# A change to a kernel

A Trainium2 kernel in raw Bass. Each change is traced through the code before it is run; then its result is given, and at the end why.

## The inputs

From the reference program:

~~~python
kernel_name = 'mk_adaln_ffn_d1_seqx_r8_f71a4a'
_drawn_inputs = setup_inputs
def setup_inputs(seed: int=0):
    np.random.seed(seed)
    _w = jnp.asarray
    def _rec_inputs():
        import jax
        import jax.numpy as jnp
        _rk = jax.random.key(seed)
        x = -8.015e-05 + 0.9999 * jax.random.normal(jax.random.fold_in(_rk, 1), (128, 32, 256), jnp.float32)
        _lenS = 32 - jax.random.randint(jax.random.fold_in(_rk, 7), (128,), 0, max(1, 32 // 4) + 1, jnp.int32)
        _lenS2 = 32 - jax.random.randint(jax.random.fold_in(_rk, 8), (128,), 0, max(1, 32 // 4) + 1, jnp.int32)
        cond_1024 = 0.00191187 + 0.999416 * jax.random.normal(jax.random.fold_in(_rk, 11), (128, 128), jnp.float32)
        return (x, cond_1024)
    x, cond_1024 = _rec_inputs()
    def _L0_cond_setup():
        import jax, jax.numpy as jnp
        import numpy as np
        B, N, V_DIM, Q_DIM = (32, 100, 256, 128)
        key = jax.random.key(seed)
        k1, k2, k3, k4 = jax.random.split(key, 4)
        v = jax.random.normal(k1, (B, N, V_DIM), dtype=jnp.float32)
        q = jax.random.normal(k2, (B, Q_DIM), dtype=jnp.float32)
        W3 = jax.random.normal(k3, (Q_DIM, V_DIM), dtype=jnp.float32) * (1.0 / np.sqrt(Q_DIM))
        b3 = jnp.zeros((V_DIM,), dtype=jnp.float32)
        W2 = jax.random.normal(k4, (V_DIM, V_DIM), dtype=jnp.float32) * (1.0 / np.sqrt(V_DIM))
        b2 = jnp.zeros((V_DIM,), dtype=jnp.float32)
        return {'v': v, 'q': q, 'W3': W3, 'b3': b3, 'W2': W2, 'b2': b2}
    _L0_cond_all = _L0_cond_setup()
    _L0_cond_in = {k: v for k, v in _L0_cond_all.items() if k in ('W3', 'b3', 'W2', 'b2')}
    del _L0_cond_all
    def _L0_ffn_setup():
        import jax, jax.numpy as jnp
        import numpy as np
        D_MODEL = 256
        HIDDEN = int(2 * D_MODEL * 4 / 3)
        def ternary_quant(w):
            s = jnp.mean(jnp.abs(w))
            q = jnp.clip(jnp.round(w / s), -1.0, 1.0) * s
            return w + jax.lax.stop_gradient(q - w)
        key = jax.random.key(seed)
        k0, k1, k2, k3 = jax.random.split(key, 4)
        x = jax.random.normal(k0, (4, 512, D_MODEL), dtype=jnp.float32)
        std_in = 1.0 / np.sqrt(D_MODEL)
        std_h = 1.0 / np.sqrt(HIDDEN)
        w1 = jax.random.uniform(k1, (HIDDEN, D_MODEL), jnp.float32, -std_in, std_in)
        w3 = jax.random.uniform(k2, (HIDDEN, D_MODEL), jnp.float32, -std_in, std_in)
        w2 = jax.random.uniform(k3, (D_MODEL, HIDDEN), jnp.float32, -std_h, std_h)
        return {'x': x, 'w1': w1, 'w3': w3, 'w2': w2}
    _L0_ffn_all = _L0_ffn_setup()
    _L0_ffn_in = {k: v for k, v in _L0_ffn_all.items() if k in ('w1', 'w3', 'w2')}
    del _L0_ffn_all
    return {'x': x, 'cond_1024': cond_1024, 'L0_cond_W3': _L0_cond_in['W3'], 'L0_cond_b3': _L0_cond_in['b3'], 'L0_cond_W2': _L0_cond_in['W2'], 'L0_cond_b2': _L0_cond_in['b2'], 'L0_ffn_w1': _L0_ffn_in['w1'], 'L0_ffn_w3': _L0_ffn_in['w3'], 'L0_ffn_w2': _L0_ffn_in['w2']}
def setup_inputs(seed=0):
    import zlib
    import numpy as np
    out = dict(_drawn_inputs(seed))
    spreads = {'L0_cond_b3': (0.0, 0.1), 'L0_cond_b2': (0.0, 0.8)}
    factors = {}
    for name, (base, spread) in spreads.items():
        noise = np.random.default_rng([zlib.crc32(name.encode()), seed]).standard_normal(out[name].shape)
        drawn = base * np.exp(spread * noise) if base else spread * noise
        out[name] = jnp.asarray(drawn.astype(out[name].dtype))
    for name, factor in factors.items():
        out[name] = (out[name] * factor).astype(out[name].dtype)
    return out
~~~

## The kernel

This version passes the check below.

~~~python
from contextlib import ExitStack
import concourse.bass as bass
from concourse import mybir
F32 = mybir.dt.float32
F32R = mybir.dt.float32r
BF16 = mybir.dt.bfloat16
ALU = mybir.AluOpType
ACT = mybir.ActivationFunctionType
AX = mybir.AxisListType
P = 128
WARM_UP = 5
BANK = 512
def adaln_ternary_ffn_kernel(nc, x, cond, W3, b3, W2, b2, w1, w3, w2, out):
    B, S, D = x.shape
    Q = cond.shape[1]
    H = w1.shape[0]
    DC = D // P
    HC = H // P
    HR = H - HC * P
    HR2 = 64
    RM = HR2 + HR
    W2_HALF = (HC + 1) // 2
    STEPS = HC + 1
    PARTS = [range(0, 2), range(2, STEPS)]
    LOADED = STEPS // 2
    GT = BANK
    NG = B * S // GT
    TT = GT // P
    HALVES = 2
    NH = NG * HALVES
    HT = GT // HALVES
    HB = HT // S
    HTT = TT // HALVES
    AHEAD = 2
    EARLY = AHEAD * HALVES
    SUMMED = (1, 2)
    NCT = 4
    SUM_AT = range(STEPS + 2, (NG - 1) * STEPS, STEPS)
    FIRST_OUT = 5
    TURNED = range(NG - 1)
    NC = 4
    BT = 32
    QB = P // BT
    HTB = HT // BT
    W_COUNT = float(H * D)
    assert B == P and Q == P and HR <= HR2 and RM <= P and NG == 8 and HT % S == 0 and DC == 2 and STEPS == 6 and EARLY == 4 and S == BT and len(SUM_AT) == NG - AHEAD
    x_v = x.rearrange("b s d -> (b s) d").rearrange("(g t p) d -> g p t d", t=TT, p=P)
    x_b = x.rearrange("b s d -> (b s) d").rearrange("(n b t) (c q e) -> n q t c b e", b=HTB, t=BT, c=DC, e=BT)
    out_b = out.rearrange("b s d -> (b s) d").rearrange("(g b t) (c q e) -> g q t c b e", b=GT // BT, t=BT, c=DC, e=BT)
    out_v = out.rearrange("b s d -> (b s) d").rearrange("(g t p) d -> g p t d", t=TT, p=P)
    with ExitStack() as ctx:
        def sb(name, shape, dt):
            return ctx.enter_context(nc.sbuf_tensor(name, shape, dt))
        def sem(name):
            return ctx.enter_context(nc.semaphore(name))
        cond_sb = sb("cond_sb", [P, Q], F32)
        b_rows = sb("b_rows", [2 * DC, P], F32)
        condT = sb("condT", [P, B], F32)
        b_cols = sb("b_cols", [P, 2 * DC], F32)
        b3_col = [b_cols[:, c:c + 1] for c in range(DC)]
        b2_col = [b_cols[:, DC + c:DC + c + 1] for c in range(DC)]
        W3_sb = sb("W3_sb", [P, D], F32)
        W2_sb = sb("W2_sb", [P, DC, D], F32)
        qT = sb("qT", [P, NH, DC, HB], F32)
        w1_sb = sb("w1_sb", [P, STEPS, D], F32)
        w3_sb = sb("w3_sb", [P, STEPS, D], F32)
        w2_sb = sb("w2_sb", [P, DC, H], F32)
        w1_t = sb("w1_t", [P, STEPS, D], BF16)
        w3_t = sb("w3_t", [P, STEPS, D], BF16)
        w2_t = sb("w2_t", [P, DC, H], BF16)
        abs_sums = sb("abs_sums", [P, 3, 2], F32)
        scales = sb("scales", [P, 3], F32)
        limits = sb("limits", [P, 3], F32)
        inverse = sb("inverse", [P, 3], F32)
        checked = sb("checked", [P, 3], F32)
        out_scale = sb("out_scale", [P, 1], F32)
        T13 = sb("T13", [P, DC, 2 * HC * P + 2 * HR2], F32R)
        T2 = sb("T2", [P, STEPS, D], F32R)
        ident = sb("ident", [P, P], F32)
        ident16 = sb("ident16", [P, P], BF16)
        ones = sb("ones", [P, P], F32)
        mix = sb("mix", [P, P], F32)
        warm = sb("warm", [P, 1], F32)
        xo = sb("xo", [P, AHEAD + 1, TT, D], F32)
        sizes = [sb(f"size{k}", [P, n], F32) for k, n in enumerate((STEPS * D, STEPS * D, DC * H))]
        xb = sb("xb", [P, NH, DC, HT], F32)
        turned = sb("turned", [P, 2, DC, GT], F32)
        xT = sb("xT", [P, 2, DC, HT], F32)
        vsum = sb("vsum", [P, 2, DC * HB], F32)
        y = sb("y", [P, 2, DC, HT], F32)
        x1 = sb("x1", [P, 2, DC, HT], F32)
        ct = sb("ct", [P, NCT, DC, HT], F32)
        c_hi = sb("c_hi", [P, NC, DC, GT], F32R)
        c_lo = sb("c_lo", [P, NC, DC, GT], F32R)
        silu = sb("silu", [P, 2, GT], F32)
        gf = sb("gf", [P, 3, GT], F32)
        g_hi = [sb(f"g_hi{j}", [P, GT], F32R) for j in range(HC)]
        g_lo = [sb(f"g_lo{j}", [P, GT], F32R) for j in range(HC)]
        g_rest = sb("g_rest", [P, GT], F32R)
        bank = ctx.enter_context(nc.psum_tensor("bank", [P, 8, BANK], F32))
        h1 = [bank[:, 2 * s, :] for s in range(2)]
        h3 = [bank[:, 2 * s + 1, :] for s in range(2)]
        o = [bank[:, 4 + b, :].rearrange("p (t d) -> p t d", t=2) for b in range(TT // 2)]
        o_turned = [bank[:, 4 + c, :] for c in range(DC)]
        o_last = bank[:, 6, 0:D]
        condT_ps = bank[:, 4, 0:B]
        b_cols_ps = bank[:, 3, 0:2 * DC]
        qT_ps = bank[:, 5, 0:DC * B].rearrange("p (c b) -> p c b", c=DC)
        sums_ps = [bank[:, b, 0:2] for b in (4, 5, 7)]
        w13_ps = [[bank[:, 2 + k + 2 * part, :].bitcast(BF16)[:, 0:DC * len(PARTS[part]) * P]
                   .rearrange("p (c n) -> p c n", c=DC) for part in range(2)] for k in range(2)]
        w2_ps = [bank[:, 4 + b, :].bitcast(BF16) for b in range(2)]
        def mixed_of(n):
            return bank[:, (6, 0, 2, 0)[n], :]
        def z_of(n):
            b = (7, 1, 7, 6)[n] if n < EARLY else (7, 6)[n % 2]
            return bank[:, b, :].rearrange("p (c n) -> p c n", c=DC)
        got_cond, got_W3, got_W2, got_b = sem("got_cond"), sem("got_W3"), sem("got_W2"), sem("got_b")
        got_w1, got_w3 = [[sem(f"got_w{k}_{part}") for part in range(2)] for k in (1, 3)]
        got_w2 = sem("got_w2")
        got_first = [sem(f"got_first{t}") for t in range(HTT)]
        got_half = [sem(f"got_half{n}") for n in range(1, EARLY)]
        got_blocks = [sem(f"got_blocks{n}") for n in range(NH)]
        got_group = sem("got_group")
        stored = sem("stored")
        turned_stored = [sem(f"turned_stored{s}") for s in range(2)]
        added = sem("added")
        const_ready = sem("const_ready")
        zeroed = sem("zeroed")
        mix_ready = sem("mix_ready")
        first_part_done = sem("first_part_done")
        condT_done, condT_copied = sem("condT_done"), sem("condT_copied")
        b_cols_done, b_cols_copied = sem("b_cols_done"), sem("b_cols_copied")
        q_done, q_ready = sem("q_done"), sem("q_ready")
        abs_done, sums_done, limit_done = sem("abs_done"), sem("sums_done"), sem("limit_done")
        scale_step = sem("scale_step")
        first_abs_done = sem("first_abs_done")
        ternary_done = [sem(f"ternary_done{k}") for k in range(3)]
        checked_done = sem("checked_done")
        first_hi_done, early_hi_done, early_lo_done = sem("first_hi_done"), sem("early_hi_done"), sem("early_lo_done")
        wT_done = sem("wT_done")
        part_done = [sem("w1_part_done"), sem("w3_part_done")]
        T1_copied, T3_copied, T2_copied = sem("T1_copied"), sem("T3_copied"), sem("T2_copied")
        mixed_done, xT_done, vsum_done, y_done, x1_done = sem("mixed_done"), sem("xT_done"), sem("vsum_done"), sem("y_done"), sem("x1_done")
        z_done, relu_done, c_hi_done, c_lo_done = sem("z_done"), sem("relu_done"), sem("c_hi_done"), sem("c_lo_done")
        h1_done, h3_done = sem("h1_done"), sem("h3_done")
        silu_done, g_done, g_hi_done, g_lo_done = sem("silu_done"), sem("g_done"), sem("g_hi_done"), sem("g_lo_done")
        o_done = [sem(f"o_done{b}") for b in range(2)]
        o_free = [sem(f"o_free{b}") for b in range(2)]
        block = ctx.enter_context(nc.Block())
        def by_batch(ap):
            return ap.rearrange("p (b s) -> p b s", s=S)
        def flat(ap):
            return ap.rearrange("p c n -> p (c n)")
        def over_sequence(ap):
            return ap.unsqueeze(2).broadcast_to([P, DC * HB, S])
        def half_of(tensor, n):
            return tensor[:, n // HALVES % NC, :, n % HALVES * HT:(n % HALVES + 1) * HT]
        def kept(g):
            return xo[:, min(g, AHEAD)]
        def rows_of(j):
            return slice(0, P) if j < HC else slice(0, HR)
        def summed_at(m):
            return (SUM_AT.index(m) + AHEAD) * HALVES if m in SUM_AT else None
        @block.sync
        def _(sp):
            for free in o_free:
                sp.sem_inc(free, 1)
            def load_half(n):
                g, h = n // HALVES, n % HALVES
                sp.dma_start(kept(g)[:, h * HTT:(h + 1) * HTT], x_v[g, :, h * HTT:(h + 1) * HTT]).then_inc(got_half[n - 1], 16)
            def load_w13(w_sb, w, got):
                cut = LOADED * P
                sp.dma_start(w_sb[:, 0:LOADED, :], w[0:cut, :].rearrange("(j p) d -> p j d", p=P)).then_inc(got[0], 16)
                sp.dma_start(w_sb[:, LOADED:HC, :], w[cut:HC * P, :].rearrange("(j p) d -> p j d", p=P)).then_inc(got[1], 16)
                sp.dma_start(w_sb[0:HR, HC, :], w[HC * P:H, :]).then_inc(got[1], 16)
            sp.dma_start(kept(0)[:, 0], x_v[0, :, 0]).then_inc(got_first[0], 16)
            sp.dma_start(W3_sb[:], W3).then_inc(got_W3, 16)
            sp.dma_start(kept(0)[:, 1], x_v[0, :, 1]).then_inc(got_first[1], 16)
            load_half(1)
            sp.dma_start(W2_sb[:], W2.rearrange("(c p) n -> p c n", p=P)).then_inc(got_W2, 16)
            load_half(2)
            sp.wait_ge(zeroed, 2)
            load_w13(w1_sb, w1, got_w1)
            load_half(3)
            load_w13(w3_sb, w3, got_w3)
            sp.dma_start(w2_sb[:], w2.rearrange("(c p) h -> p c h", p=P)).then_inc(got_w2, 16)
            def load_blocks(n):
                for q in range(QB):
                    sp.dma_start(xb[q * BT:(q + 1) * BT, n].rearrange("t c (b e) -> t c b e", e=BT), x_b[n, q]
                                 ).then_inc(got_blocks[n], 16)
            for n in [*range(EARLY, EARLY + 3 * HALVES), *range(EARLY), *range(EARLY + 3 * HALVES, NH)]:
                load_blocks(n)
            sp.dma_start(kept(NG - 1), x_v[NG - 1]).then_inc(got_group, 16)
            for g in TURNED:
                sp.wait_ge(added, DC * (g + 1))
                for q in range(QB):
                    sp.dma_start(out_b[g, q], turned[q * BT:(q + 1) * BT, g % 2].rearrange("t c (b e) -> t c b e", e=BT)
                                 ).then_inc(turned_stored[g % 2], 16)
            for b, t0, t1, n in ((0, 0, 2, 1), (1, 2, 3, 1), (1, 3, 4, 2)):
                sp.wait_ge(o_free[b], NG + n)
                sp.dma_start(out_v[NG - 1, :, t0:t1], kept(NG - 1)[:, t0:t1]).then_inc(stored, 16)
            sp.wait_ge(stored, 16 * (TT // 2 + 1))
            for s in range(2):
                sp.wait_ge(turned_stored[s], 16 * QB * len(TURNED[s::2]))
        @block.gpsimd
        def _(pool):
            nc.gpsimd.memset(ident[:], 0.0).then_inc(const_ready, 1)
            pool.wait_ge(const_ready, 1)
            nc.gpsimd.affine_select(out=ident[:], in_=ident[:], compare_op=ALU.not_equal, fill=1.0, base=0,
                                    pattern=[[-1, P]], channel_multiplier=1).then_inc(const_ready, 1)
            nc.gpsimd.memset(w1_sb[:, HC, :], 0.0).then_inc(zeroed, 1)
            nc.gpsimd.memset(w3_sb[:, HC, :], 0.0).then_inc(zeroed, 1)
            pool.wait_ge(const_ready, 2)
            nc.gpsimd.tensor_copy(ident16[:], ident[:]).then_inc(const_ready, 1)
            nc.gpsimd.memset(ones[:], 1.0).then_inc(const_ready, 1)
            nc.gpsimd.memset(T2[:, HC, :].bitcast(F32), 0.0).then_inc(zeroed, 1)
            nc.gpsimd.memset(g_rest[:].bitcast(F32), 0.0).then_inc(zeroed, 1)
            def scale_by_q(n):
                pool.wait_ge(y_done, n - EARLY + 1 + len(SUMMED))
                pool.wait_ge(z_done, n - 1)
                nc.gpsimd.tensor_tensor(by_batch(flat(x1[:, n % 2])), by_batch(flat(y[:, n % 2])),
                                        over_sequence(flat(qT[:, n])), ALU.mult).then_inc(x1_done, 1)
            def lo_of_c(n):
                pool.wait_ge(c_hi_done, n - EARLY + 1)
                nc.gpsimd.tensor_tensor(half_of(c_lo, n), ct[:, n % NCT], half_of(c_hi, n).bitcast(F32),
                                        ALU.subtract).then_inc(c_lo_done, 1)
            for n in range(HALVES):
                pool.wait_ge(relu_done, DC * (n + 1))
                nc.gpsimd.tensor_copy(half_of(c_hi, n), ct[:, n % NCT]).then_inc(first_hi_done, 1)
            pool.wait_ge(early_lo_done, 1)
            pool.wait_ge(x1_done, EARLY)
            for n in range(1, EARLY):
                if n < HALVES:
                    pool.wait_ge(first_hi_done, n + 1)
                else:
                    pool.wait_ge(early_hi_done, n - HALVES + 1)
                nc.gpsimd.tensor_tensor(half_of(c_lo, n), ct[:, n % NCT], half_of(c_hi, n).bitcast(F32),
                                        ALU.subtract).then_inc(early_lo_done, 1)
            def add_x(g):
                for c in range(DC):
                    pool.wait_ge(o_free[c], g + 2)
                    for h in range(HALVES):
                        pool.wait_ge(got_blocks[g * HALVES + h], 16 * QB)
                    there = turned[:, g % 2, c].rearrange("p (h n) -> p h n", h=HALVES)
                    nc.gpsimd.tensor_tensor(there, there, xb[:, g * HALVES:(g + 1) * HALVES, c], ALU.add).then_inc(added, 1)
            for n in range(EARLY, NH, HALVES):
                for i in range(HALVES):
                    scale_by_q(n + i)
                if n // HALVES > AHEAD:
                    add_x(n // HALVES - AHEAD)
                for i in range(HALVES):
                    lo_of_c(n + i)
            add_x(TURNED[-1])
        @block.scalar
        def _(act):
            act.dma_start(cond_sb[:], cond).then_inc(got_cond, 16)
            act.dma_start(b_rows[0:DC, :], b3.rearrange("(c p) -> c p", p=P)).then_inc(got_b, 16)
            act.dma_start(b_rows[DC:2 * DC, :], b2.rearrange("(c p) -> c p", p=P)).then_inc(got_b, 16)
            act.wait_ge(const_ready, 2)
            nc.scalar.activation(warm[:], ident[:, 0:1], ACT.Silu)
            act.wait_ge(condT_done, 1)
            nc.scalar.copy(condT[:], condT_ps).then_inc(condT_copied, 1)
            act.wait_ge(b_cols_copied, 1)
            def relu(n):
                act.wait_ge(z_done, n + 1)
                if n >= NCT + EARLY:
                    act.wait_ge(c_lo_done, n - NCT - EARLY + 1)
                elif n >= NCT:
                    act.wait_ge(early_lo_done, n - NCT + 1)
                for c in range(DC):
                    nc.scalar.activation(ct[:, n % NCT, c, :], z_of(n)[:, c, :], ACT.Relu, bias=b2_col[c]
                                         ).then_inc(relu_done, 1)
            def hi_of_c(n):
                act.wait_ge(relu_done, DC * (n + 1))
                nc.scalar.copy(half_of(c_hi, n), ct[:, n % NCT]).then_inc(c_hi_done, 1)
            def abs_sum(k, w_sb, part, got, count):
                act.wait_ge(got, count)
                flat_w = w_sb[:].rearrange("p a b -> p (a b)")
                half = LOADED * D if k < 2 else H
                cols = slice(part * half, (part + 1) * half)
                nc.scalar.activation(sizes[k][:, cols], flat_w[:, cols], ACT.Abs,
                                     accum_out=abs_sums[:, k, part:part + 1]).then_inc(abs_done, 1)
            def signs_of_T13(k, part, copied):
                act.wait_ge(part_done[k], part + 1)
                first, whole = PARTS[part][0], len(PARTS[part]) - part
                nc.scalar.activation(T13[:, :, (k * HC + first) * P:(k * HC + first + whole) * P],
                                     w13_ps[k][part][:, :, 0:whole * P], ACT.Sign).then_inc(copied, 1)
                if part:
                    rest = 2 * HC * P + k * HR2
                    nc.scalar.activation(T13[:, :, rest:rest + HR2], w13_ps[k][part][:, :, whole * P:whole * P + HR2],
                                         ACT.Sign).then_inc(copied, 1)
            def signs_of_T2():
                act.wait_ge(wT_done, 1)
                act.wait_ge(zeroed, 4)
                nc.scalar.activation(T2[:, 0:W2_HALF, :],
                                     w2_ps[0][:, 0:W2_HALF * D].rearrange("p (j d) -> p j d", d=D), ACT.Sign
                                     ).then_inc(T2_copied, 1)
            def signs_of_T2_end():
                nc.scalar.activation(T2[:, W2_HALF:HC, :],
                                     w2_ps[1][:, 0:(HC - W2_HALF) * D].rearrange("p (j d) -> p j d", d=D), ACT.Sign
                                     ).then_inc(T2_copied, 1)
                for row in (0, HR2):
                    nc.scalar.activation(T2[row:row + HR, HC, :],
                                         w2_ps[1][0:HR, (HC - W2_HALF) * D:(STEPS - W2_HALF) * D], ACT.Sign
                                         ).then_inc(T2_copied, 1)
            relu(0)
            abs_sum(0, w1_sb, 0, got_w1[0], 16)
            abs_sum(0, w1_sb, 1, got_w1[1], 32)
            relu(1)
            abs_sum(1, w3_sb, 0, got_w3[0], 16)
            abs_sum(1, w3_sb, 1, got_w3[1], 32)
            signs_of_T13(0, 0, T1_copied)
            relu(2)
            signs_of_T13(1, 0, T3_copied)
            abs_sum(2, w2_sb, 1, got_w2, 16)
            def silu_step(m):
                j = m % STEPS
                r = rows_of(j)
                act.wait_ge(h1_done, m + 1)
                if m >= 2:
                    act.wait_ge(g_done, m - 1)
                nc.scalar.activation(silu[r, m % 2, :], h1[j % 2][r], ACT.Silu, scale=checked[r, 0:1]
                                     ).then_inc(silu_done, 1)
            def hi_step(m):
                j = m % STEPS
                act.wait_ge(g_done, m + 1)
                hi = g_hi[j][:] if j < HC else g_rest[0:HR, :]
                nc.scalar.copy(hi, gf[rows_of(j), m % 3, :]).then_inc(g_hi_done, 1)
            act.wait_ge(checked_done, 1)
            silu_step(0)
            relu(3)
            signs_of_T13(0, 1, T1_copied)
            signs_of_T13(1, 1, T3_copied)
            for m in range(NG * STEPS):
                n = summed_at(m)
                if n is not None:
                    hi_step(m)
                    for i in range(HALVES):
                        relu(n + i)
                        hi_of_c(n + i)
                if m + 1 < NG * STEPS:
                    silu_step(m + 1)
                if n is None:
                    hi_step(m)
                if m == 1:
                    signs_of_T2()
                if m == 2:
                    signs_of_T2_end()
        @block.tensor
        def _(pe):
            def mix_x(n):
                if n:
                    pe.wait_ge(got_half[n - 1], 16)
                if n == 3:
                    pe.wait_ge(x1_done, 2)
                if n == 2:
                    pe.wait_ge(b_cols_done, 1)
                mixed = mixed_of(n)
                for t in range(HTT):
                    if n == 0 and t == 1:
                        transpose_b()
                        project_q()
                    if n == 0:
                        pe.wait_ge(got_first[t], 16)
                    for c in range(DC):
                        there = mixed[:, c * HT + t * P:c * HT + (t + 1) * P]
                        rows = kept(n // HALVES)[:, n % HALVES * HTT + t, c * P:(c + 1) * P]
                        if n in SUMMED:
                            last = pe.transpose(there, rows, ident[:])
                        else:
                            last = pe.matmul(there, rows, mix[:], start=True, stop=True)
                last.then_inc(mixed_done, 1)
            def project_q():
                pe.wait_ge(got_W3, 16)
                pe.wait_ge(condT_copied, 1)
                for c in range(DC):
                    pe.matmul(qT_ps[:, c, :], W3_sb[:, c * P:(c + 1) * P], condT[:], start=True, stop=True
                              ).then_inc(q_done, 1)
            def transpose_b():
                pe.wait_ge(got_b, 16 * 2)
                pe.transpose(b_cols_ps, b_rows[:], ident[0:2 * DC, 0:2 * DC]).then_inc(b_cols_done, 1)
            def project_by_parts(n):
                z = z_of(n)
                for k in range(DC):
                    if k:
                        pe.wait_ge(x1_done, n + 1)
                    else:
                        pe.wait_ge(first_part_done, n + 1)
                    for c in range(DC):
                        last = pe.matmul(z[:, c, :], W2_sb[:, k, c * P:(c + 1) * P], x1[:, n % 2, k, :],
                                         start=(k == 0 and c == 0), stop=(k == DC - 1), skip_group_check=True)
                last.then_inc(z_done, 1)
            def project_c(n):
                pe.wait_ge(x1_done, n + 1)
                if n >= EARLY:
                    pe.wait_ge(relu_done, DC * (n - n % HALVES))
                elif n == 2:
                    pe.wait_ge(relu_done, DC)
                z = z_of(n)
                for c in range(DC):
                    for k in range(DC):
                        last = pe.matmul(z[:, c, :], W2_sb[:, k, c * P:(c + 1) * P], x1[:, n % 2, k, :],
                                         start=(k == 0), stop=(k == DC - 1))
                last.then_inc(z_done, 1)
            def sum_partitions(k):
                if k == 2:
                    pe.wait_ge(first_abs_done, 1)
                pe.wait_ge(abs_done, (2, 4, 5)[k])
                pe.matmul(sums_ps[k], ones[:], abs_sums[:, k, :], start=True, stop=True).then_inc(sums_done, 1)
            def transpose_w13(k, part, w_t):
                pe.wait_ge(ternary_done[k], part + 1)
                for c in range(DC):
                    for i, j in enumerate(PARTS[part]):
                        last = pe.transpose(w13_ps[k][part][:, c, i * P:(i + 1) * P], w_t[:, j, c * P:(c + 1) * P],
                                            ident16[:])
                last.then_inc(part_done[k], 1)
            def transpose_w2():
                pe.wait_ge(ternary_done[2], 1)
                pe.wait_ge(T3_copied, 3)
                for j in range(STEPS):
                    rows = P if j < HC else HR
                    for c in range(DC):
                        col = (j % W2_HALF) * D + c * P
                        last = pe.transpose(w2_ps[j // W2_HALF][0:rows, col:col + P], w2_t[:, c, j * P:j * P + rows],
                                            ident16[:])
                last.then_inc(wT_done, 1)
            filler = nc.const_aps.tensor(1.0, [P, BANK], BF16)
            for _ in range(WARM_UP):
                pe.matmul(bank[:, 7, :], filler[:, 0:P], filler, start=True, stop=True)
            pe.wait_ge(const_ready, 2)
            pe.wait_ge(got_cond, 16)
            pe.transpose(condT_ps, cond_sb[:], ident[:]).then_inc(condT_done, 1)
            def keep_busy(n):
                for _ in range(n):
                    pe.matmul(bank[:, 7, 0:P], filler[:, 0:P], filler[:, 0:P], start=True, stop=True)
            keep_busy(2)
            pe.wait_ge(mix_ready, 6)
            mix_x(0)
            keep_busy(3)
            mix_x(1)
            pe.wait_ge(got_W2, 16)
            project_by_parts(0)
            mix_x(2)
            project_by_parts(1)
            mix_x(3)
            pe.wait_ge(const_ready, 4)
            sum_partitions(0)
            project_c(2)
            pe.wait_ge(x1_done, EARLY - 1)
            transpose_w13(0, 0, w1_t)
            pe.wait_ge(q_ready, DC)
            sum_partitions(1)
            project_c(3)
            transpose_w13(1, 0, w3_t)
            def hidden_product(m, dst, col, done):
                g, j = m // STEPS, m % STEPS
                w = P if j < HC else RM
                passes = [(k, part) for k in range(DC) for part in (c_hi, c_lo)]
                for i, (k, part) in enumerate(passes):
                    last = pe.matmul(dst[j % 2][0:w, :], T13[:, k, col:col + w], part[:, g % NC, k, :],
                                     start=(i == 0), stop=(i == len(passes) - 1))
                last.then_inc(done, 1)
            def h1_step(m):
                j = m % STEPS
                g = m // STEPS
                if j == 0 and g < AHEAD:
                    pe.wait_ge(early_lo_done, HALVES * (g + 1))
                elif j == 0:
                    pe.wait_ge(c_lo_done, HALVES * (g - AHEAD + 1))
                if m >= 2:
                    pe.wait_ge(g_done, m - 1)
                hidden_product(m, h1, (j if j < HC else 2 * HC) * P, h1_done)
            def h3_step(m):
                hidden_product(m, h3, (HC + m % STEPS) * P, h3_done)
            def output_share(m, b, tiles):
                g, j = m // STEPS, m % STEPS
                pe.wait_ge(g_lo_done, m + 1)
                parts = [(g_hi[j], P), (g_lo[j], P)] if j < HC else [(g_rest, RM)]
                if j == 0:
                    pe.wait_ge(o_free[b], g + 1)
                for i, (part, rows) in enumerate(parts):
                    for n, (t, out_ps) in enumerate(tiles.items()):
                        last = pe.matmul(out_ps, part[0:rows, t * P:(t + 1) * P], T2[0:rows, j, :],
                                         start=(j == 0 and i == 0 and n == 0), stop=(j == HC),
                                         skip_group_check=True)
                if j == HC:
                    last.then_inc(o_done[b], 1)
            def turned_step(m):
                g, j = m // STEPS, m % STEPS
                pe.wait_ge(g_lo_done, m + 1)
                parts = [(g_hi[j], P), (g_lo[j], P)] if j < HC else [(g_rest, RM)]
                if m == 0:
                    pe.wait_ge(T2_copied, 4)
                for c in range(DC):
                    if j == 0:
                        pe.wait_ge(o_free[c], g + 1)
                    for i, (part, rows) in enumerate(parts):
                        last = pe.matmul(o_turned[c], T2[0:rows, j, c * P:(c + 1) * P], part[0:rows, :],
                                         start=(j == 0 and i == 0), stop=(j == HC))
                    if j == HC:
                        last.then_inc(o_done[c], 1)
            def output_step(m):
                if m // STEPS in TURNED:
                    turned_step(m)
                    return
                for b in range(TT // 2):
                    output_share(m, b, {2 * b + t: o[b][:, t, :] for t in range(2)})
            pe.wait_ge(x1_done, EARLY)
            pe.wait_ge(T1_copied, 1)
            h1_step(0)
            pe.wait_ge(relu_done, DC * HALVES)
            pe.wait_ge(T3_copied, 1)
            h3_step(0)
            transpose_w13(0, 1, w1_t)
            h1_step(1)
            transpose_w13(1, 1, w3_t)
            pe.wait_ge(relu_done, DC * (EARLY - 1))
            sum_partitions(2)
            h3_step(1)
            LAST = (NG - 1) * STEPS
            for m in range(NG * STEPS):
                j = m % STEPS
                if m >= 2:
                    if m == 2:
                        pe.wait_ge(T1_copied, 3)
                    h1_step(m)
                    if m == 2:
                        pe.wait_ge(T3_copied, 3)
                    if j < HC:
                        h3_step(m)
                if m == 2:
                    transpose_w2()
                n = summed_at(m)
                if n is not None:
                    project_c(n)
                    project_c(n + 1)
                ready = m - 2
                if FIRST_OUT <= m < LAST + 2 and (ready % STEPS != 0 or n is not None):
                    if m == FIRST_OUT:
                        for late in range(ready):
                            output_step(late)
                    elif ready % STEPS == 1 and summed_at(m - 1) is None:
                        output_step(ready - 1)
                    output_step(ready)
            pe.wait_ge(relu_done, DC * NH)
            last_tiles = [(0, {0: o[0][:, 0, :], 1: o[0][:, 1, :]}), (1, {2: o[1][:, 0, :]}), (1, {3: o_last})]
            for j in range(STEPS - 3):
                for b, tiles in last_tiles:
                    output_share(LAST + j, b, tiles)
            for b, tiles in last_tiles:
                for j in range(STEPS - 3, STEPS):
                    output_share(LAST + j, b, tiles)
        @block.vector
        def _(dve):
            def scale_mixed(n):
                if n in SUMMED:
                    dve.wait_ge(y_done, nth_summed(n))
                else:
                    dve.wait_ge(mixed_done, n + 1)
                if n >= 2:
                    dve.wait_ge(z_done, n - 1)
                whole = flat(y[:, n % 2]) if n in SUMMED else mixed_of(n)
                nc.vector.tensor_tensor(by_batch(flat(x1[:, n % 2])), by_batch(whole),
                                        over_sequence(flat(qT[:, n])), ALU.mult).then_inc(x1_done, 1)
            def scale_by_parts(n):
                if n in SUMMED:
                    dve.wait_ge(y_done, nth_summed(n))
                else:
                    dve.wait_ge(mixed_done, n + 1)
                for k, done in enumerate((first_part_done, x1_done)):
                    whole = y[:, n % 2, k] if n in SUMMED else mixed_of(n)[:, k * HT:(k + 1) * HT]
                    nc.vector.tensor_tensor(by_batch(x1[:, n % 2, k]), by_batch(whole),
                                            qT[:, n, k].unsqueeze(2).broadcast_to([P, HB, S]), ALU.mult).then_inc(done, 1)
            def transpose_x(n):
                dve.wait_ge(got_blocks[n], 16 * QB)
                if n >= EARLY + 2:
                    dve.wait_ge(y_done, nth_summed(n - 2))
                nc.vector.transpose(flat(xT[:, n % 2]), flat(xb[:, n])).then_inc(xT_done, 1)
            def transposed(n):
                return mixed_of(n) if n in SUMMED else flat(xT[:, n % 2])
            def nth_summed(n):
                return SUMMED.index(n) + 1 if n in SUMMED else n - EARLY + 1 + len(SUMMED)
            def sum_sequence(n):
                if n in SUMMED:
                    dve.wait_ge(mixed_done, n + 1)
                else:
                    dve.wait_ge(xT_done, n - EARLY + 1)
                nc.vector.tensor_reduce(vsum[:, n % 2, :], by_batch(transposed(n)), AX.X, ALU.add).then_inc(vsum_done, 1)
            def add_sum(n):
                dve.wait_ge(vsum_done, nth_summed(n))
                if n >= EARLY:
                    dve.wait_ge(x1_done, max(n - 1, SUMMED[-1] + 1))
                nc.vector.scalar_tensor_tensor(
                    out=by_batch(flat(y[:, n % 2])), in0=by_batch(transposed(n)), scalar=float(S),
                    in1=over_sequence(vsum[:, n % 2, :]), op0=ALU.mult, op1=ALU.add).then_inc(y_done, 1)
            def early_lo(n):
                dve.wait_ge(first_hi_done, n + 1)
                nc.vector.tensor_tensor(half_of(c_lo, n), ct[:, n % NCT], half_of(c_hi, n).bitcast(F32),
                                        ALU.subtract).then_inc(early_lo_done, 1)
            def early_hi(n):
                dve.wait_ge(relu_done, DC * (n + 1))
                nc.vector.tensor_copy(half_of(c_hi, n), ct[:, n % NCT]).then_inc(early_hi_done, 1)
            def flat_weight(w):
                return w[:].rearrange("p a b -> p (a b)")
            def abs_sum(k, w_sb, n, got):
                dve.wait_ge(got, 16)
                nc.vector.scalar_tensor_tensor(out=sizes[k][:, 0:n], in0=flat_weight(w_sb)[:, 0:n], scalar=-1.0,
                                               in1=flat_weight(w_sb)[:, 0:n], op0=ALU.mult, op1=ALU.max,
                                               accum_out=abs_sums[:, k, 0:1]).then_inc(first_abs_done, 1)
            def limit(k):
                dve.wait_ge(sums_done, k + 1)
                nc.vector.tensor_scalar(limits[:, k:k + 1], sums_ps[k][:, 0:1], sums_ps[k][:, 1:2], 0.5 / W_COUNT,
                                        ALU.add, ALU.mult).then_inc(limit_done, 1)
            def above_limit(k, w_sb, w_t, cols):
                dve.wait_ge(limit_done, k + 1)
                nc.vector.scalar_tensor_tensor(out=flat_weight(w_t)[:, cols], in0=sizes[k][:, cols],
                                               scalar=limits[:, k:k + 1], in1=flat_weight(w_sb)[:, cols],
                                               op0=ALU.is_gt, op1=ALU.mult).then_inc(ternary_done[k], 1)
            def check_scales(cols, step):
                nc.vector.tensor_scalar(scales[:, cols], limits[:, cols], 2.0, None, ALU.mult).then_inc(scale_step, 1)
                dve.wait_ge(scale_step, step + 1)
                nc.vector.reciprocal(inverse[:, cols], scales[:, cols]).then_inc(scale_step, 1)
                dve.wait_ge(scale_step, step + 2)
                nc.vector.scalar_tensor_tensor(out=checked[:, cols], in0=inverse[:, cols], scalar=0.0,
                                               in1=scales[:, cols], op0=ALU.mult, op1=ALU.add
                                               ).then_inc(checked_done, 1)
            nc.vector.memset(mix[:], 0.0).then_inc(mix_ready, 1)
            dve.wait_ge(mix_ready, 1)
            for i in range(P // S):
                nc.vector.memset(mix[i * S:(i + 1) * S, i * S:(i + 1) * S], 1.0).then_inc(mix_ready, 1)
            dve.wait_ge(const_ready, 2)
            dve.wait_ge(mix_ready, 5)
            nc.vector.scalar_tensor_tensor(out=mix[:], in0=ident[:], scalar=float(S), in1=mix[:], op0=ALU.mult,
                                           op1=ALU.add).then_inc(mix_ready, 1)
            dve.wait_ge(b_cols_done, 1)
            nc.vector.tensor_copy(b_cols[:], b_cols_ps).then_inc(b_cols_copied, 1)
            dve.wait_ge(b_cols_copied, 1)
            dve.wait_ge(q_done, DC)
            for c in range(DC):
                nc.vector.tensor_scalar(qT[:, :, c, :], qT_ps[:, c, :].rearrange("p (h b) -> p h b", b=HB), b3_col[c], 0.0,
                                        ALU.add, ALU.max).then_inc(q_ready, 1)
            dve.wait_ge(q_ready, DC)
            parts = [slice(part[0] * D, (part[-1] + 1) * D) for part in PARTS]
            scale_by_parts(0)
            for n in SUMMED:
                sum_sequence(n)
                add_sum(n)
                if n < HALVES:
                    scale_by_parts(n)
                else:
                    scale_mixed(n)
            early_lo(0)
            limit(0)
            above_limit(0, w1_sb, w1_t, parts[0])
            scale_mixed(3)
            limit(1)
            above_limit(1, w3_sb, w3_t, parts[0])
            check_scales(slice(0, 1), 0)
            above_limit(0, w1_sb, w1_t, parts[1])
            above_limit(1, w3_sb, w3_t, parts[1])
            abs_sum(2, w2_sb, H, got_w2)
            early_hi(2)
            def g_step(m):
                g, j = m // STEPS, m % STEPS
                r = rows_of(j)
                dve.wait_ge(silu_done, m + 1)
                if m >= 3:
                    dve.wait_ge(g_lo_done, m - 2)
                if j < HC:
                    dve.wait_ge(h3_done, g * HC + j + 1)
                second = h3[j % 2] if j < HC else h1[j % 2][HR2:RM, :]
                if g == 0:
                    nc.vector.tensor_tensor(gf[r, m % 3, :], silu[r, m % 2, :], second, ALU.mult).then_inc(g_done, 1)
                else:
                    nc.vector.scalar_tensor_tensor(out=gf[r, m % 3, :], in0=second, scalar=out_scale[r], in1=silu[r, m % 2, :],
                                                   op0=ALU.mult, op1=ALU.mult).then_inc(g_done, 1)
            def lo_step(m):
                j = m % STEPS
                dve.wait_ge(g_hi_done, m + 1)
                hi = g_hi[j][:] if j < HC else g_rest[0:HR, :]
                lo = g_lo[j][:] if j < HC else g_rest[HR2:RM, :]
                nc.vector.tensor_tensor(lo, gf[rows_of(j), m % 3, :], hi.bitcast(F32), ALU.subtract
                                        ).then_inc(g_lo_done, 1)
            def residual(g, b, out_ps, t0, t1, done):
                dve.wait_ge(o_done[b], done)
                dve.wait_ge(got_group, 16)
                xg = kept(g)[:, t0:t1, :]
                nc.vector.tensor_tensor(xg, out_ps, xg, ALU.add).then_inc(o_free[b], 1)
            def scale_and_add_x(c):
                dve.wait_ge(o_free[c], 2)
                for n in range(HALVES):
                    dve.wait_ge(got_blocks[n], 16 * QB)
                there = turned[:, 0, c].rearrange("p (h n) -> p h n", h=HALVES)
                nc.vector.scalar_tensor_tensor(out=there, in0=there, scalar=out_scale[:, 0:1], in1=xb[:, 0:HALVES, c],
                                               op0=ALU.mult, op1=ALU.add).then_inc(added, 1)
            def turn(g, c):
                dve.wait_ge(o_done[c], g + 1)
                if g - 2 in TURNED:
                    dve.wait_ge(turned_stored[g % 2], 16 * QB * (g // 2))
                nc.vector.transpose(turned[:, g % 2, c], o_turned[c]).then_inc(o_free[c], 1)
            def due_in(steps, m):
                n = summed_at(m + steps)
                return n if n is not None and n > EARLY else EARLY if summed_at(m + steps - 1) == EARLY else None
            for m in range(NG * STEPS + 1):
                g, j = m // STEPS, m % STEPS
                if 0 < g < NG and j == 2:
                    for c in range(DC):
                        turn(g - 1, c)
                if m < NG * STEPS:
                    g_step(m)
                if m:
                    lo_step(m - 1)
                if m == 1:
                    early_hi(3)
                if m == 0:
                    limit(2)
                    above_limit(2, w2_sb, w2_t, slice(0, DC * H))
                if m == 5:
                    check_scales(slice(1, 3), 2)
                    dve.wait_ge(checked_done, 2)
                    nc.vector.tensor_tensor(out_scale[:], checked[:, 1:2], checked[:, 2:3], ALU.mult
                                            ).then_inc(scale_step, 1)
                    dve.wait_ge(scale_step, 5)
                if summed_at(m + 6) is not None:
                    transpose_x(summed_at(m + 6))
                n = due_in(6, m)
                if n is not None:
                    sum_sequence(n)
                n = due_in(5, m)
                if n is not None:
                    add_sum(n)
                n = due_in(4, m)
                if n is not None:
                    transpose_x(n + 1)
                n = due_in(3, m)
                if n is not None:
                    sum_sequence(n + 1)
                n = due_in(2, m)
                if n is not None:
                    add_sum(n + 1)
                if m == STEPS + 2:
                    for c in range(DC):
                        scale_and_add_x(c)
            residual(NG - 1, 0, o[0], 0, 2, NG)
            residual(NG - 1, 1, o[1][:, 0:1, :], 2, 3, NG)
            residual(NG - 1, 1, o_last.unsqueeze(1), 3, 4, NG + 1)
_INS = ["x", "cond_1024", "L0_cond_W3", "L0_cond_b3", "L0_cond_W2", "L0_cond_b2", "L0_ffn_w1", "L0_ffn_w3", "L0_ffn_w2"]
_OUTS = [((128, 32, 256), "float32")]
def kernel(**inputs):
    import numpy as _np
    import concourse.bacc as _bacc
    from concourse import mybir as _mybir
    from concourse.bass_utils import run_bass_kernel_spmd as _run
    nc = _bacc.Bacc("TRN2", target_bir_lowering=False, num_devices=1)
    arrays, args = {}, []
    for name in _INS:
        a = _np.ascontiguousarray(inputs[name])
        arrays[f"in_{name}_dram"] = a
        args.append(nc.dram_tensor(f"in_{name}_dram", a.shape, _mybir.dt.from_np(a.dtype), kind="ExternalInput").ap())
    for i, (shape, dtype) in enumerate(_OUTS):
        dt = _mybir.dt.from_np(_np.dtype(dtype))
        args.append(nc.dram_tensor(f"out_{i}_dram", shape, dt, kind="ExternalOutput").ap())
    adaln_ternary_ffn_kernel(nc, *args)
    r = _run(nc, [arrays], core_ids=[0])
    return r.results[0]["out_0_dram"]
~~~

## The check

Each version is built for the chip and then run in the instruction-level simulator with its race detector on. The run must end, and the outputs must be finite and agree with the reference within bounds. A version can fail by a data race, a semaphore race, a deadlock, NaN or inf, wrong values, a read of memory that it has not written, or a refusal by the build. The simulator fills memory that was never written with NaN and refuses most reads of bytes that still belong to an earlier tile. The race detector takes semaphore waits and drains, with what follows from them, as order. Queue order serves between TensorE's matmuls and transposes, except in the row-tile case below; on another engine it does not order a compute instruction's write after an earlier compute instruction's read, whatever the distance. It also counts as data races, when nothing orders them, two engines on one PSUM bank and 32-partition quadrant, reads included; two matmuls from different row tiles of one tiling mode into one bank and quadrant; and two Pool instructions in which different Q7 cores both read or both write the same 16 partitions, the cores being counted from each operand's start partition. A wait on an engine's compute instruction covers its earlier compute instructions. Most reads of SBUF or PSUM bytes last written under another tensor's name are refused, padding included.

## Change 1, to the kernel above

~~~diff
--- before.py
+++ after.py
@@ -41,6 +41,7 @@
     NC = 4
     BT = 32
     QB = P // BT
+    QF = HALVES * HB
     HTB = HT // BT
     W_COUNT = float(H * D)
     assert B == P and Q == P and HR <= HR2 and RM <= P and NG == 8 and HT % S == 0 and DC == 2 and STEPS == 6 and EARLY == 4 and S == BT and len(SUM_AT) == NG - AHEAD
@@ -131,7 +132,7 @@
         first_part_done = sem("first_part_done")
         condT_done, condT_copied = sem("condT_done"), sem("condT_copied")
         b_cols_done, b_cols_copied = sem("b_cols_done"), sem("b_cols_copied")
-        q_done, q_ready = sem("q_done"), sem("q_ready")
+        q_done, q_ready, q_rest_ready = sem("q_done"), sem("q_ready"), sem("q_rest_ready")
         abs_done, sums_done, limit_done = sem("abs_done"), sem("sums_done"), sem("limit_done")
         scale_step = sem("scale_step")
         first_abs_done = sem("first_abs_done")
@@ -262,6 +263,10 @@
             act.wait_ge(condT_done, 1)
             nc.scalar.copy(condT[:], condT_ps).then_inc(condT_copied, 1)
             act.wait_ge(b_cols_copied, 1)
+            act.wait_ge(q_done, DC)
+            for c in range(DC):
+                nc.scalar.activation(qT[:, HALVES:NH, c, :], qT_ps[:, c, QF:B].rearrange("p (h b) -> p h b", b=HB), ACT.Relu,
+                                     bias=b3_col[c]).then_inc(q_rest_ready, 1)
             def relu(n):
                 act.wait_ge(z_done, n + 1)
                 if n >= NCT + EARLY:
@@ -450,6 +455,7 @@
             pe.wait_ge(x1_done, EARLY - 1)
             transpose_w13(0, 0, w1_t)
             pe.wait_ge(q_ready, DC)
+            pe.wait_ge(q_rest_ready, DC)
             sum_partitions(1)
             project_c(3)
             transpose_w13(1, 0, w3_t)
@@ -554,6 +560,7 @@
         @block.vector
         def _(dve):
             def scale_mixed(n):
+                dve.wait_ge(q_rest_ready, DC)
                 if n in SUMMED:
                     dve.wait_ge(y_done, nth_summed(n))
                 else:
@@ -638,8 +645,8 @@
             dve.wait_ge(b_cols_copied, 1)
             dve.wait_ge(q_done, DC)
             for c in range(DC):
-                nc.vector.tensor_scalar(qT[:, :, c, :], qT_ps[:, c, :].rearrange("p (h b) -> p h b", b=HB), b3_col[c], 0.0,
-                                        ALU.add, ALU.max).then_inc(q_ready, 1)
+                nc.vector.tensor_scalar(qT[:, 0:HALVES, c, :], qT_ps[:, c, 0:QF].rearrange("p (h b) -> p h b", b=HB), b3_col[c],
+                                        0.0, ALU.add, ALU.max).then_inc(q_ready, 1)
             dve.wait_ge(q_ready, DC)
             parts = [slice(part[0] * D, (part[-1] + 1) * D) for part in PARTS]
             scale_by_parts(0)
~~~

### Trace

1. The hunks, in order.
 - Constants: `QF = HALVES * HB` is new. HT = 512/2 = 256 and HB = 256/32 = 8, so QF = 16.
 - Semaphores: `q_rest_ready` is new.
 - Scalar queue: after `act.wait_ge(b_cols_copied, 1)` come `act.wait_ge(q_done, DC)` and two Relu activations. They read `qT_ps[:, c, QF:B]` and write `qT[:, HALVES:NH, c, :]`.
 - Tensor queue: a wait `q_rest_ready >= 2` is added before `sum_partitions(1)`.
 - Vector `scale_mixed`: a wait `q_rest_ready >= 2` is added at the top.
 - Vector `qT` writer: it is narrowed to `qT[:, 0:HALVES, c, :]` from `qT_ps[:, c, 0:QF]`.

2. Shapes. NG = 8 and NH = 16, so `qT` is [128, 16, 2, 8]. The Scalar part writes halves 2..15, which is 14 × 8 = 112 elements per c. Its input covers columns 16..127, which is 112 elements, rearranged to (14, 8). The Vector part writes halves 0 and 1, 2 × 8 = 16 elements, from columns 0..15. The two parts cover all 16 halves without overlap in SBUF. The shapes agree.

3. Legality. ScalarE may read PSUM and write SBUF in fp32. The bias `b3_col[c]` is a [128, 1] fp32 SBUF column. Relu(1·x + b3) equals max(x + b3, 0), the same function that the Vector form computes with `ALU.add, ALU.max`. There is no refusal here and no change of values.

4. Is `b_cols` written before ScalarE uses it as bias? The Vector `tensor_copy(b_cols[:], b_cols_ps)` increments `b_cols_copied`, and `act.wait_ge(b_cols_copied, 1)` stands directly before the new wait. That read is ordered.

5. Is `qT_ps` written before both reads? `project_q` issues two matmuls, c = 0 and c = 1, each with `.then_inc(q_done, 1)`. Both readers wait for `q_done >= 2`. The PE writes are complete before either read.

6. Could the new Scalar wait deadlock?
 - PE reaches `transpose_b` and `project_q` inside `mix_x(0)` at t = 1.
 - It needs `got_b` = 32, `got_W3` = 16 and `condT_copied` = 1.
 - The Scalar queue starts both `b_rows` loads and performs the `condT` copy before its new wait.
 - `b_cols_copied` needs only `b_cols_done` on the Vector side, and `transpose_b` raises that before `project_q`.
 - So `q_done` reaches 2 without any later Scalar instruction, and no cycle forms.

7. Readers of `qT`.
 - `scale_by_parts(0)` and `scale_by_parts(1)` read halves 0 and 1, which VectorE wrote and which `dve.wait_ge(q_ready, DC)` covers.
 - `scale_mixed(2)` and `scale_mixed(3)` read halves 2 and 3, written by ScalarE and covered by the new `dve.wait_ge(q_rest_ready, DC)`.
 - Pool `scale_by_q(4)` waits for `y_done >= 3`. The third increment is `add_sum(4)`, later on the Vector queue than `scale_mixed(2)`, whose `q_rest_ready` wait precedes it.
 - `scale_by_q(15)` waits for `y_done >= 14` and is further along the same chain.
 Every read is covered.

8. The semaphore `q_rest_ready` has two increments, both from Scalar, and both waits ask for the full 2. Nothing clears it. No different set of increments can satisfy a wait.

9. Later writes to bank 5. `sums_ps[1]` is bank 5, written by `sum_partitions(1)`. Before it stand `pe.wait_ge(q_ready, DC)` and the new `pe.wait_ge(q_rest_ready, DC)`, so both engines' reads of `qT_ps` are finished. The PE side of bank 5 is ordered. `transpose_w13(1, 0)`, with `w13_ps[1][0]` in bank 2 + 1 + 0 = 3, lies elsewhere. `w13_ps[1][1]` (bank 5) comes later still.

10. Do the two new sets of reads meet each other in the bank? `qT_ps = bank[:, 5, 0:DC * B]` is 256 fp32 columns, 1024 bytes, inside the single 2 KiB bank 5 and over all 128 partitions. For c = 0 VectorE reads columns 0..15 and ScalarE reads 16..127. For c = 1 VectorE reads 128..143 and ScalarE reads 144..255. The bytes are disjoint, but both engines use bank 5 in all four 32-partition quadrants. The Trainium skill's PSUM page says that ScalarE-read with VectorE-read on one bank and quadrant raises `PSUM_COLLISION`, even at disjoint columns, and that guarding must go by bank and quadrant rather than address. The check counts the same thing as a data race.

11. Is there an order between them that would close this?
 - Scalar's waits before its reads are `const_ready`, `condT_done`, `b_cols_copied >= 1` and `q_done >= 2`.
 - Vector's waits before its reads are `b_cols_copied >= 1` and `q_done >= 2`.
 - For Vector first, Scalar would need, before its reads, a wait on `q_ready` or on a later Vector increment, directly or through another engine, but the Scalar queue has none there. `b_cols_copied` comes from the copy before Vector's `q_done` wait, so it says nothing about the two `tensor_scalar` instructions.
 - For Scalar first, Vector would need a wait on `q_rest_ready` before its reads. The only such wait is in `scale_mixed`, first called for n = 2, after those reads.
 Both engines are released by the same second increment of `q_done`, and neither direction has a path. The question stays open against the code.

12. Other new neighbours on the Scalar queue. The `condT_ps` copy in bank 4 precedes the new reads. `relu(0)` reads `z_of(0)` in bank 7 afterwards. While ScalarE reads bank 5, PE may be running `mix_x(0)` (bank 6), `keep_busy` (bank 7) or `mix_x(1)` (bank 0). No third engine joins bank 5.

13. Weighing. Arithmetic, coverage of `qT`, semaphore counts and progress all hold. The one fault is the pair of unordered PSUM reads of bank 5 by ScalarE and VectorE, both released by `q_done >= 2`. It exists on every schedule as a missing order, and in practice the reads start at about the same time. The forecast is that the race detector reports a data race, a PSUM bank conflict, between the new Scalar Relu and the narrowed Vector `tensor_scalar`.

Verdict before the run: it fails with a data race (chance of passing: 4 in 100).

### Result

The version failed with a data race.

~~~text
PsumBankConflict: PSUM bank conflict (core 0): Activation READ(bank) and the earlier DVE READ(bank) both use PSUM bank 5, partitions 0-31, and nothing orders them: the earlier instruction is DVE instruction #9 and engine Activation is only synchronized with DVE instructions through #7.
Prior Instruction I-1574 : DVE TensorScalarPtr out=[dt.float32@qT_set+8:[[256, 128], [16, 2], [1, 8]]] in=[dt.float32@bank_set+2688:[[4096, 128], [1, 16]], dt.float32@b_cols_set+1:[[4, 128], [1, 1]], 0] op0=AluOpType.add reverse0=False op1=AluOpType.max reverse1=False apply_transpose=False is_tensor_scalar_addr=False is_scalar_tensor_tensor=False is_tensor_tensor_scan=False negate_second_output=False  update:S[q_ready]++1
Current Instruction I-323 : ACT Activation wait:S[q_done]>=2 out=[dt.float32@qT_set+32:[[256, 128], [16, 14], [1, 8]]] in=[dt.float32@bank_set+2576:[[4096, 128], [1, 112]], dt.float32@b_cols_set:[[4, 128], [1, 1]], 1, 0] func=ActivationFunctionType.Relu  update:S[q_rest_ready]++1
~~~

## Trying a fix

Steps 10 and 11 found it: DVE #9 is the c = 1 `tensor_scalar` (`bank_set+2688`), I-323 the c = 0 Relu (`bank_set+2576`), and #7 is the `b_cols` copy. The repair tried here orders them; Scalar waiting for `q_ready` lets Vector's critical first halves go first.

~~~diff
--- before.py
+++ after.py
@@ -265,4 +265,5 @@
             act.wait_ge(b_cols_copied, 1)
             act.wait_ge(q_done, DC)
+            act.wait_ge(q_ready, DC)
             for c in range(DC):
                 nc.scalar.activation(qT[:, HALVES:NH, c, :], qT_ps[:, c, QF:B].rearrange("p (h b) -> p h b", b=HB), ACT.Relu,
~~~

`q_ready` reaches 2 only when both Vector reads of bank 5 have finished, so both Relu reads follow them, and the tensor queue still waits for `q_rest_ready` before it writes that bank. Vector needs nothing from Scalar beyond the `condT` copy to raise `q_ready`, so no cycle forms. The remaining risk is a fault that stopped runs could hide, chiefly the strided `qT` writes; their elements are disjoint, so a pass is very likely. Chance of passing: 94 in 100.

The patched version passed the check.

The pass confirms the missing order. The added wait cures the fault and gives up only the overlap of the bank 5 reads; the chip was not tried. Vector waiting on `q_rest_ready` before its reads would also serve. The kept `q_done` wait is implied by `q_ready`. "Vector needs nothing from Scalar beyond the `condT` copy" is false: the Scalar queue also starts the `cond_sb` and `b_rows` loads, but earlier, so no cycle forms.

## Why change 1 failed

By the stated check and the Trainium skill's PSUM page, two engines' accesses to one bank and 32-partition quadrant need an order, reads included. Before the change VectorE alone read `qT_ps`, so no second reader needed ordering.

On a chip, overlapping reads raise `PSUM_COLLISION` and mostly return wrong data, by the same page. Whether they would overlap here was not run, but the shared release makes it likely.

The trace in hindsight. The forecast was right, and by the real cause; steps 10 and 11 decided it. Two lists are short without changing the outcome: step 6 says that `b_cols_copied` needs only `b_cols_done` on the Vector side, and step 11 lists two Vector waits, but that queue first waits on `mix_ready` and `const_ready` too, which Vector and Pool raise without Scalar. Step 11 also leaves out Vector's wait on `b_cols_done`, which PE raises; it does not order the two readers either. The patched version's pass supports steps 3 and 7 to 9 on values, coverage and counts, and step 6's conclusion on progress, in the simulator, since it keeps those lines. No second fault was named.

To carry over. When two engines access PSUM, compare bank and quadrant instead of columns, and look for a wait, or a chain of waits through other engines, that puts one access after the other; a shared wait on the producer does not order two readers.
